# A change to a kernel

A Trainium2 kernel in raw Bass. Each change is traced through the code before it is run; then its result is given, and at the end why.

## The inputs

From the reference program:

~~~python
kernel_name = 'mk_decoder_preln_d1_seqx_r8_92bb44'
~~~

The reference program's inputs, by name, type and shape:

~~~text
x: float32 [8, 256, 256]
ctx_1024: float32 [8, 64, 128]
mask_BxS2_bf1: bool [8, 64]
L0_attn_weight_qkv: float32 [3072, 256]
L0_attn_weight_proj: float32 [256, 2048]
L0_xattn_Wq: float32 [256, 2048]
L0_xattn_Wk: float32 [128, 1024]
L0_xattn_Wv: float32 [128, 1024]
L0_xattn_Wo: float32 [2048, 256]
L0_ffn_gate_kernel: float32 [256, 8]
L0_ffn_w0_kernel: float32 [8, 256, 512]
L0_ffn_w1_kernel: float32 [8, 256, 512]
L0_ffn_wo_kernel: float32 [8, 512, 256]
~~~

## The kernel

This version passes the check below. Parts that the changes do not touch are left out, as marked.

~~~python
import math
from contextlib import ExitStack
import concourse.bass as bass
from concourse import mybir
F32 = mybir.dt.float32
F32R = mybir.dt.float32r
BF16 = mybir.dt.bfloat16
I32 = mybir.dt.int32
U8 = mybir.dt.uint8
ALU = mybir.AluOpType
ACT = mybir.ActivationFunctionType
AX_X = mybir.AxisListType.X
P = 128
# ... lines 14 to 24 left out
def mm3(pe, out, lhsT, rhs, first, last):
    pe.matmul(out, lhsT.hi, rhs.hi, start=first, stop=False, skip_group_check=True)
    pe.matmul(out, lhsT.hi, rhs.lo, start=False, stop=False, skip_group_check=True)
    return pe.matmul(out, lhsT.lo, rhs.hi, start=False, stop=last, skip_group_check=True)
class Common:
    pass
class Banks:
    def __init__(self):
        self.uses, self.at = {}, {}
    def use(self, bank, name):
        order = self.uses.setdefault(bank, [])
        order.append(name)
        self.at[name] = (bank, len(order))
    def bank(self, name):
        return self.at[name][0]
    def count(self, name):
        return self.at[name][1]
def self_attention(nc, cm, w_qkv, w_proj):
    S, HID, NT, D, HC = cm.S, cm.HID, cm.NT, P, cm.HC
    NH = w_proj.shape[1]
    NKV = (w_qkv.shape[2] // D - NH) // 2
    QPG = NH // NKV
    PAIRS, TP, TT = cm.PAIRS, cm.TP, cm.TT
    SCALE = float(D) ** -0.5
    UNITS = 2 * NH
    GROUPS = UNITS // QPG
# ... lines 51 to 54 left out
    x_all, ident, bank = cm.x_all, cm.ident, cm.bank
    hole, wide, high_end = cm.Room(cm, "a", cm.Z_AT, cm.KEEP_AT), cm.Room(cm, "a", cm.W_AT + 16384, cm.WO_AT), \
        cm.Room(cm, "a", cm.WO_AT + 4096, cm.END)
# ... lines 58 to 70 left out
    WqkvT = wide.split("WqkvT", [P, HC, (NH + 2 * NKV) * D])
    WprojT = wide.split("WprojT", [P, NH, HID])
# ... lines 73 to 75 left out
    stage = cm.Room(cm, "a", high_end.at, cm.END).tile("stage", [P, 6, 1024])
    v = high_end.split("v", [P, TT, NKV * D])
    oT = high_end.split("oT", [P, QPG, 2, P])
    xnT = high_end.split("xnT", [P, HC, TP])
# ... lines 80 to 86 left out
    part = {n: WqkvT[:, :, at] for n, at in zip(("k", "q0", "v", "q1", "q2", "q3"), qkv)}
    part.update({"p%d" % i: WprojT[:, at, :] for i, at in enumerate(proj)})
    view = {n: w_qkv[:, :, at] for n, at in zip(("k", "q0", "v", "q1", "q2", "q3"), qkv)}
    view.update({"p%d" % i: w_proj[:, at, :] for i, at in enumerate(proj)})
    slots = [stage[:, i, :] for i in range(6)] + \
            [cm.WqT[:].rearrange("p h k -> p (h k)")[:, i * 1024:(i + 1) * 1024] for i in range(4)]
    staged = {n: slots[i].rearrange("p (a b) -> p a b", a=part[n].hi.shape[1]) for i, n in enumerate(PIECES)}
    split_at = {0: "q1", 3: "p0", 5: "q2", 9: "p1", 13: "q3", 17: "p2", 21: "p3"}
    full = {n: sem("full_" + n) for n in ("q", "t", "s0", "s1", "o0", "o1", "y0")}
# ... lines 96 to 106 left out
    first = [(("xt", 0, 0), "q"), (("xt", 0, 1), "t"), (("k", 0, 0), "o0"), (("q", 0, 0, 0), "o1"),
             (("q", 0, 0, 1), "y0"), (("q", 0, 0, 2), "q")]
# ... lines 109 to 174 left out
    with nc.Block() as block:
        @block.sync
        def _(sp):
            sp.dma_start(x_all[:, 0:TT, :], x_v[:, 0:TT, :]).then_inc(x_loaded, 16)
            for n in PIECES:
                sp.dma_start(staged[n], view[n]).then_inc(w_loaded[n], 16)
            sp.dma_start(x_all[:, TT:, :], x_v[:, TT:, :]).then_inc(x_rest_loaded, 16)
            sp.wait_ge(w_lo, len(PIECES))
            cm.load_cross_inputs(sp)
            sp.wait_ge(nobody_made, 2)
            sp.dma_start(cm.slots.rearrange("(n p) r -> p n r", p=P),
                         nobody[:].unsqueeze(1).to_broadcast([P, cm.slots.shape[0] // P, cm.ROW]))\
                .then_inc(cm.cleared, 16)
            sp.dma_start(cm.out[NT * P:, :], nobody[:, 0:HID]).then_inc(cm.cleared, 16)
            last = ("xt", PAIRS - 1, 1)
            sp.wait_ge(full[banks.bank(last)], banks.count(last))
            cm.load_cross_keys(sp)
        @block.gpsimd
        def _(pool):
# ... lines 194 to 206 left out
            pool.iota(nobody[:, HID:HID + 1].bitcast(I32), pattern=[[0, 1]], base=NT * P, channel_multiplier=1)\
# ... lines 208 to 213 left out
            for s in range(2, ALL + 2):
                u = s - 2
                pool.wait_ge(rinv_ready, u + 1)
                for i, (a, b) in enumerate(((0, P), (P, CW))):
# ... lines 218 to 223 left out
        def _(act):
            def high(name):
# ... lines 226 to 230 left out
                act.wait_ge(full[n], banks.count(name))
# ... lines 232 to 235 left out
            def exponential(u):
                act.wait_ge(masked_ready, 2 * (u + 1))
                if u >= 3:
                    act.wait_ge(full["t"], banks.count(("t", u - 3)))
                for i, (a, b) in enumerate(((0, P), (P, CW))):
# ... lines 241 to 249 left out
            for name, _ in first[3:]:
# ... lines 251 to 267 left out
        def _(dve):
# ... lines 269 to 314 left out
            for name, _ in first[3:]:
                low(name)
            dve.wait_ge(mask_made, 3)
            for s in range(STEPS):
# ... lines 319 to 323 left out
                if s < ALL:
                    n = banks.bank(("s", s))
                    dve.wait_ge(full[n], banks.count(("s", s)))
                    for i, (a, b) in enumerate(((0, P), (P, CW))):
# ... lines 328 to 354 left out
        def _(pe):
# ... lines 356 to 367 left out
            def fill(name):
# ... lines 369 to 375 left out
                elif what == "v":
                    t = name[2]
                    for c in range(HC):
                        ins = mm3(pe, bank[n][:], xnT[:, c, t * P:(t + 1) * P], WqkvT[:, c, V_AT:Q_AT],
                                  c == 0, c == HC - 1)
                else:
                    col = K_AT + name[2] * D if what == "k" else Q_AT + (QPG * name[2] + name[3]) * D
                    for c in range(HC):
                        ins = mm3(pe, bank[n][:], WqkvT[:, c, col:col + D], xnT[:, c, :], c == 0, c == HC - 1)
                ins.then_inc(full[n], 1)
            def scores(u):
# ... lines 387 to 394 left out
                mm3(pe, bank[n][:, P:CW], qT[:, i, b * S + P:b * S + S], kT[:, g, b * S:b * S + S],
                    True, True).then_inc(full[n], 1)
            def transposes(u):
# ... lines 398 to 401 left out
                ins.then_inc(full["t"], 1)
            def values(G):
                p, g, b, _ = unit(G * QPG)
# ... lines 405 to 410 left out
                mm3(pe, bank["o0"][:], vg[:, 2 * b, :], pT[:, 0, :, :].view("p h q -> p (h q)"), True, True)\
                    .then_inc(full["o0"], 1)
                wait_free(("o", G, 1))
                mm3(pe, bank["o1"][:], vg[:, 2 * b, :], pT[:, 1, :, :].view("p h q -> p (h q)"), True, False)
                mm3(pe, bank["o1"][:], vg[:, 2 * b + 1, :], pT[:, 2, :, :].view("p h q -> p (h q)"), False, True)\
                    .then_inc(full["o1"], 1)
            def project(G, i):
                p, g, b, _ = unit(G * QPG)
# ... lines 419 to 425 left out
                for t in range(2):
                    ins = mm3(pe, y[:, t * HID:(t + 1) * HID], oT[:, i, t, :], WprojT[:, h, :],
# ... lines 428 to 439 left out
            for name, _ in first[3:]:
# ... lines 441 to 467 left out
class Order:
    def __init__(self):
        self.at, self.last, self.counts = {}, {}, {}
    def use(self, bank, name, who):
        full, half, free = self.counts.get(bank, (0, 0, 0))
        self.counts[bank] = (full + 1, half + (who == "both"), free + (who != ""))
        self.at[name] = (bank, who, self.counts[bank], self.last.get(bank))
        self.last[bank] = name
    def bank(self, name):
        return self.at[name][0]
    def who(self, name):
        return self.at[name][1]
    def full(self, name):
        return self.at[name][2][0]
# ... lines 482 to 493 left out
def cross_and_experts(nc, cm, mask, Wq, Wk, Wv, Wo, gate, w0, w1, we):
    HID, NT, HC, PAIRS, TP, TT, S = cm.HID, cm.NT, cm.HC, cm.PAIRS, cm.TP, cm.TT, cm.S
    D = P
# ... lines 497 to 503 left out
    NM = NH // 4 * HC
    x_all, ident, bank, slots, out = cm.x_all, cm.ident, cm.bank, cm.slots, cm.out
# ... lines 506 to 508 left out
    ROW = cm.ROW
    ID, WEIGHT = HID, HID + 1
# ... lines 511 to 517 left out
    GROUPS = [(p * TT, TT) for p in range(PAIRS - 1)] + [(NT - TT, TT // 2), (NT - TT // 2, TT // 2)]
    GL = len(GROUPS) - 1
    group_of = {first + i: g for g, (first, n) in enumerate(GROUPS) for i in range(n)}
    def sem(name):
        return cm.sems.enter_context(nc.semaphore("b_" + name))
    def room(at, end):
        return cm.Room(cm, "b", at, end)
    w_room = room(cm.W_AT + 16384, cm.WO_AT)
    wo = w_room.tile("wo", [P, NH, HID])
    VWs = w_room.split("VWs", [P, NG, 2 * HID])
    M = w_room.split("M", [P, HC, 2, NH, S2])
    VW = w_room.split("VW", [P, NG, 2, HID])
    wo_room = room(cm.WO_AT + 4096, cm.PT_HI_AT)
# ... lines 531 to 533 left out
    xnT = wo_room.split("xnT", [P, HC, TP])
    pT_lo = wo_room.tile("pT_lo", [P, 2, NJ, P], F32R)
    pT = Split(room(cm.PT_HI_AT, cm.XN_AT).tile("pT_hi", [P, 2, NJ, P], F32R), pT_lo)
    xn = room(cm.XN_AT, cm.PROB_AT).tile("xn", [P, TT, HID])
    prob = room(cm.PROB_AT, cm.END).tile("prob", [P, 2, NH * S2])
    early = room(cm.PROB_AT, cm.END)
    keep = early.tile("keep", [P, PAIRS * KP])
    share = early.tile("share", [P, P])
    small = room(cm.SMALL_AT, cm.W_AT)
    bias_at = small.at
    bias = small.tile("bias", [P, PAIRS * KP], F32R)
    share_r = small.tile("share_r", [P, P], F32R)
    rowmax = small.tile("rowmax", [P, 2, NH])
    rowsum = small.tile("rowsum", [P, 2, NH])
    rinv = small.tile("rinv", [P, 2, NH])
    ln_stats = small.tile("ln_stats", [P, TT, 6])
    ln_mv = small.tile("ln_mv", [P, TT, 2])
    ln_var = small.tile("ln_var", [P, TT])
    ln_rstd = small.tile("ln_rstd", [P, TT])
    minus_half = small.tile("minus_half", [P, TT])
    g_stats = small.tile("g_stats", [P, TT, 6])
    g_mv = small.tile("g_mv", [P, TT, 2])
    g_var = small.tile("g_var", [P, TT])
    g_rstd = small.tile("g_rstd", [P, TT])
    g_shift = small.tile("g_shift", [P, TT])
    gate_w = small.tile("gate", [P, HC, E])
    experts = small.tile("experts", [P, TT, E])
    onehot = small.tile("onehot", [P, 2, TT, E])
    taken = small.tile("taken", [P, NT, E], BF16)
    sofar = small.tile("sofar", [P, E], BF16)
    sums = small.tile("sums", [P, E])
    earlier = small.tile("earlier", [P, P], BF16)
    ones = small.tile("ones", [P, P], BF16)
    top = small.tile("top", [P, 2, TT])
    chosen = small.tile("chosen", [P, TT])
    gap = small.tile("gap", [P, TT])
    gap_plus = small.tile("gap_plus", [P, TT])
    second = small.tile("second", [P, TT])
    pos = small.tile("pos", [P, 2, TT])
    pos_i = small.tile("pos_i", [P, len(GROUPS), 2, TT], I32)
    small = room(max(cm.KEEP_AT, small.at), cm.W_AT)
    logits = small.tile("logits", [P, TT, E])
    work = small.tile("work", [P, TT, E])
    pair_bytes = TT * HID * 4
    packed_bytes = TT * ROW * 4
    zone_z = room(cm.Z_AT, cm.SMALL_AT).tile("packed_z", [P, TT, ROW])
    zone_x = room(0, packed_bytes).tile("packed_x", [P, TT, ROW])
    zone_y = room(packed_bytes, 2 * packed_bytes).tile("packed_y", [P, TT, ROW])
# ... lines 582 to 590 stand in the diff
    before = late.tile("before", [P, E, E])
    tiles_cmp = late.tile("tiles_cmp", [P, E, NT])
    tile_sums = late.tile("tile_sums", [P, E, E])
    tiles = late.tile("tiles", [P, E])
    start_of = late.tile("start_of", [P, E])
    end_of = late.tile("end_of", [P, E])
    base = late.tile("base", [P, E])
    table = room(cm.X_AT + 2 * pair_bytes, cm.X_AT + 3 * pair_bytes)
    begun = table.tile("begun", [P, TILES, E])
    passed = table.tile("passed", [P, TILES, E])
    place = table.tile("place", [P, TILES, E])
    late = room(bias_at, bias_at + 2048)
    expert_of = late.tile("expert_of", [P, TILES], I32)
    row_of = late.tile("row_of", [P, TILES], I32)
    expert_f = late.tile("expert_f", [P, TILES])
    row_f = late.tile("row_f", [P, TILES])
    W_all = room(cm.W_AT, cm.WO_AT).tile("W", [P, 2 * E, 2, HC * MLP], F32R)
    W = Split(W_all[:, :, 0, :], W_all[:, :, 1, :])
    We = room(cm.WO_AT, cm.PT_HI_AT).tile("We", [P, E, MC, HID])
    rows = room(cm.Z_AT, cm.SMALL_AT).tile("rows", [P, ROWBUFS, ROW])
    loop = room(cm.PT_HI_AT, cm.XN_AT)
    xT = loop.split("xT", [P, 2, HC, P])
    y = loop.tile("y", [P, 2, HID])
    interT = room(cm.PROB_AT + 4096, cm.END).tile("interT", [P, 2, MC, P])
    loop = room(cm.X_AT, cm.IDENT_AT)
    sil = loop.tile("sil", [P, 2, MLP])
    inter = loop.tile("inter", [P, 2, MLP])
    full = {n: sem("full_" + n) for n in bank}
    half = {n: sem("half_" + n) for n in bank if n != "y0"}
    free = {n: sem("free_" + n) for n in bank if n != "y0"}
    wo_loaded, wv_loaded, gate_loaded = sem("wo_loaded"), sem("wv_loaded"), sem("gate_loaded")
    consts = sem("consts")
    mask_ready, share_ready = sem("mask_ready"), sem("share_ready")
    ctx_masked = sem("ctx_masked")
    stats_done, var_ready, rstd_ready, xn_ready = sem("stats_done"), sem("var_ready"), sem("rstd_ready"), sem("xn_ready")
    max_ready, shifted, exp_done = sem("max_ready"), sem("shifted"), sem("exp_done")
    sum_ready, rinv_ready, prob_ready = sem("sum_ready"), sem("rinv_ready"), sem("prob_ready")
    VW_moved = [sem("VW_moved0"), sem("VW_moved1")]
    y_done = full["y0"]
    y_added = sem("y_added")
    g_stats_done, g_var_ready, g_rstd_ready = sem("g_stats_done"), sem("g_var_ready"), sem("g_rstd_ready")
    g_shift_ready, rows_packed, rows_again = sem("g_shift_ready"), sem("rows_packed"), sem("rows_again")
    x_stored, ids_ready = sem("x_stored"), sem("ids_ready")
    routed, taken_ready, gap_ready, gap_exp = sem("routed"), sem("taken_ready"), sem("gap_ready"), sem("gap_exp")
    first_weight, second_weight, pos_ready = sem("first_weight"), sem("second_weight"), sem("pos_ready")
    sofar_ready = sem("sofar_ready")
    scattered = [sem("scattered%d" % g) for g in range(len(GROUPS))]
# ... lines 638 to 646 left out
    start = [("k", 0, 0), ("k", 0, 1), ("v", 0, 0), ("v", 0, 1)] + [("m", 0, i) for i in range(NM)] + \
            [("xt", 0, c) for c in range(HC)] + [("vw", 0, g) for g in range(NG)]
    def fills_at(p, t, part):
        fills = []
        if p + 1 < PAIRS:
            fills = [(name[0], p + 1) + name[1:] for name in {
                (0, 0): [("k", 0)], (0, 1): [("k", 1)], (1, 0): [("v", 0)], (1, 1): [("v", 1)],
                (2, 0): [("vw", g) for g in range(3)], (2, 1): [("vw", g) for g in range(3, NG)],
                (3, 0): [("xt", c) for c in range(HC)] + [("m", i) for i in range(3)],
                (3, 1): [("m", i) for i in range(3, NM)]}[t, part]]
        if 1 <= p < PAIRS and t == 2:
            fills = [("rt", p - 1, c) for c in range(HC)] + fills if part == 0 else fills + [("gate", p - 1, 0)]
        if 2 <= p < PAIRS and (t, part) == (0, 1):
            fills = fills + [("rank", p - 2, 0)]
        if (p, t, part) == (PAIRS - 1, 3, 0):
            fills = fills + [("rank", GL - 2, 0)]
        if (p, t) == (PAIRS, 0):
            fills = [("rt", GL - 1, 0)] if part == 0 else [("gate", GL - 1, 0)]
        if (p, t) == (PAIRS, 1):
            fills = [("rank", GL - 1, 0)] if part == 0 else \
                [("rt", GL, 0), ("gate", GL, 0), ("rank", GL, 0), ("count", GL, 0)]
        return fills
    def packs_at(p, t):
        return p - 1 if 1 <= p < PAIRS and t == 1 else GL - 1 if (p, t) == (PAIRS - 1, 3) else None
    def picks_at(p, t):
        if 1 <= p < PAIRS - 1 and t == 3:
            return p - 1
        return {(PAIRS - 1, 2): GL - 2, (PAIRS, 0): GL - 1}.get((p, t))
    def places_at(p, t):
        if 2 <= p < PAIRS and t == 0:
            return p - 2
        return GL - 2 if (p, t) == (PAIRS - 1, 3) else None
    def second_at(p, t):
        return p - 2 if 2 <= p < PAIRS and t == 1 else None
    def again_by(g):
        return sum(n for (_, n), (_, b) in zip(GROUPS[:g + 1], packed) if b is not None)
# ... lines 683 to 687 left out
    READER = {"k": "act", "v": "act", "rt": "act", "gate": "act", "rank": "dve", "count": "dve"}
    order = Order()
    def use_fill(name, banks, i):
        order.use(banks[i % len(banks)], name, READER.get(name[0], "both"))
    for i, name in enumerate(start):
        use_fill(name, ("q", "t", "s0", "s1", "o0", "o1", "y1"), i)
    for p, t in SLOTS:
        if p < PAIRS:
            for j in range(2):
                order.use((("q", "t"), ("s0", "s1"))[t % 2][j], ("s", p, t, j), "")
        if earlier_tile(p, t, 2):
            order.use("y0", ("y",) + tuple(earlier_tile(p, t, 2)), "")
        for i, name in enumerate(fills_at(p, t, 0) + fills_at(p, t, 1)):
            use_fill(name, ROT[t % 2], i)
        if earlier_tile(p, t, 1):
            for j in range(2):
                order.use(("o0", "o1")[j], ("t",) + tuple(earlier_tile(p, t, 1)) + (j,), "both")
    def dst_of(name):
        what, i = name[0], name[2]
        b = bank[order.bank(name)][:]
# ... lines 708 to 711 left out
        if what == "m":
            h, c = 4 * (i // HC), i % HC
# ... lines 714 to 720 left out
        n = GROUPS[g][1]
        if what == "rt":
            if n < TT:
                return rowsT[g][:].rearrange("p c n -> p (c n)"), b
            return rowsT[g][:, i, :], b
        if what == "gate":
            return logits[:, 0:n, :], b[:, 0:n * E].rearrange("p (t e) -> p t e", e=E)
    def count(q, j, c=0):
        return j + c if q is None else q * UNROLL + (j + c)
    def wait(eng, sem, q, j, c):
        if q is not None or j + c > 0:
            eng.wait_ge(sem, count(q, j, c))
    def wait_added(eng, q, j, c):
        if q is not None:
            eng.wait_ge(row_added, q * 16 * UNROLL + 16 * (j + c))
        elif j + c > 0:
            eng.wait_ge(row_added, 16 * (j + c))
    def all_tiles(eng, run):
        for j in range(PEEL):
            run(None, j)
        with eng.Fori(0, (TILES - PEEL - UNROLL) // UNROLL) as q:
            for j in range(PEEL, PEEL + UNROLL):
                run(q, j)
        for j in range(TILES - UNROLL, TILES):
            run(None, j)
    with nc.Block() as block:
        @block.sync
        def _(sp):
            sp.dma_start(wv[:], Wv).then_inc(wv_loaded, 16)
            sp.dma_start(wo[:], Wo.rearrange("(h p) n -> p h n", p=P)).then_inc(wo_loaded, 16)
            sp.dma_start(gate_w[:], gate.rearrange("(c p) e -> p c e", p=P)).then_inc(gate_loaded, 16)
            def move(p, b):
                for src, dst in ((VWs.hi, VW.hi), (VWs.lo, VW.lo)):
                    for h in range(2):
                        sp.dma_start(dst[h * S2:(h + 1) * S2, :, b, :].bitcast(F32),
                                     src[b * S2:(b + 1) * S2, :, h * HID:(h + 1) * HID].bitcast(F32))\
                            .then_inc(VW_moved[b], 16)
            def store_x(g):
                first, n = GROUPS[g]
                sp.wait_ge(y_added, first + n)
                if g > 0:
                    sp.wait_ge(x_stored, 16 * g)
                sp.dma_start(out[first * P:(first + n) * P, :].rearrange("(t p) k -> p t k", p=P),
                             x_all[:, first:first + n, :]).then_inc(x_stored, 16)
            for p in range(PAIRS):
                for g in range(NG):
                    at = ("vw", p, g)
                    sp.wait_ge(free[order.bank(at)], order.free(at))
                for b in range(2):
                    if p > 0:
                        sp.wait_ge(y_done, TT * (p - 1) + 2 * b + 2)
                    move(p, b)
                if p > 0:
# ... lines 774 to 779 stand in the diff
            def load_rows(q, j):
                wait_added(sp, q, j, 1 - ROWBUFS)
                at = sp.value_load(row_of[0:1, bass.ds(count(q, j), 1)], min_val=0, max_val=EMPTY)
                sp.dma_start(rows[:, j % ROWBUFS, :], slots[bass.ds(at, P), :]).then_inc(rows_loaded[j % ROWBUFS], 16)
            all_tiles(sp, load_rows)
            sp.wait_ge(row_added, 16 * TILES)
        @block.gpsimd
        def _(pool):
            pool.memset(minus_half[:], -0.5).then_inc(consts, 1)
            pool.memset(share[:], 1.0 / P).then_inc(consts, 1)
            pool.wait_ge(consts, 2)
            def power(p):
                pool.wait_ge(var_ready, p + 1)
                pool.tensor_tensor(ln_rstd[:], ln_var[:], minus_half[:], ALU.pow).then_inc(rstd_ready, 1)
            def group_power(g):
                n = GROUPS[g][1]
                if g > 0:
                    pool.wait_ge(rows_packed, sum(m for _, m in GROUPS[:g]))
                pool.wait_ge(g_var_ready, g + 1)
                pool.tensor_tensor(g_rstd[:, 0:n], g_var[:, 0:n], minus_half[:, 0:n], ALU.pow).then_inc(g_rstd_ready, 1)
            def ids(g):
                first, n = GROUPS[g]
                if g == 0:
                    pool.wait_ge(cm.cleared, 32)
                if g == 1:
                    pool.wait_ge(full[order.bank(("gate", 0, 0))], order.full(("gate", 0, 0)))
                if g == 2:
                    pool.wait_ge(scattered[0], 16 * 2 * TT)
                    pool.wait_ge(full[order.bank(("gate", 1, 0))], order.full(("gate", 1, 0)))
# ... lines 809 to 816 stand in the diff
                                  channel_multiplier=1).then_inc(ids_ready, 1)
            ids_by = [sum((a is not None) + (b is not None) for a, b in packed[:g + 1]) for g in range(len(GROUPS))]
            def scatter(g, k):
                first, n = GROUPS[g]
                if k == 0:
                    pool.wait_ge(pos_ready, g + 1)
                    pool.wait_ge(ids_ready, ids_by[g])
                    pool.wait_ge(first_weight, g + 1)
                    pool.wait_ge(rows_packed, first + n)
                else:
                    pool.wait_ge(second_weight, g + 1)
                    if packed[g][1] is not None:
                        pool.wait_ge(rows_again, again_by(g))
                rows_of = packed[g][k] if packed[g][k] is not None else packed[g][0]
                for t in range(n):
                    pool.indirect_dma_start(slots[:, :], bass.IndirectOffsetOnAxis(pos_i[:, g, k, t:t + 1], 0),
                                            rows_of[:, t, :], None).then_inc(scattered[g], 16)
            power(0)
            pool.memset(ones[:], 1.0).then_inc(consts, 1)
            for e in range(E):
                pool.memset(experts[:, :, e:e + 1], float(e)).then_inc(consts, 1)
            pool.wait_ge(consts, E + 3)
            pool.affine_select(earlier[:], ones[:], pattern=[[1, P]], base=-1, channel_multiplier=-1,
                               compare_op=ALU.is_ge, fill=0.0).then_inc(consts, 1)
            ids(0)
            for p, t in SLOTS:
                q = p * TT + t
                if (p, t) == (2, 0):
                    ids(1)
                if (p, t) == (3, 0):
                    ids(2)
                if (p, t) == (3, 1):
                    group_power(2)
                    pool.iota(before[:], pattern=[[1, E], [-1, E]], base=0, channel_multiplier=0,
                              allow_small_or_imprecise_dtypes=True).then_inc(late_consts, 1)
                    pool.iota(numbers[:], pattern=[[1, TILES]], base=0, channel_multiplier=0,
                              allow_small_or_imprecise_dtypes=True).then_inc(late_consts, 1)
                    pool.iota(steps_of[:], pattern=[[0, E], [P, NT]], base=0, channel_multiplier=0,
                              allow_small_or_imprecise_dtypes=True).then_inc(late_consts, 1)
                    pool.wait_ge(late_consts, 3)
                    pool.memset(steps_of[:, :, 0:1], -1.0).then_inc(late_consts, 1)
                elif packs_at(p, t) is not None:
                    if packs_at(p, t) == GL - 1:
                        ids(GL - 1)
                    group_power(packs_at(p, t))
                if p < PAIRS:
                    pool.wait_ge(rinv_ready, q + 1)
                    pr = prob[:, t % 2, :].rearrange("p (h s) -> p h s", s=S2)
                    pool.tensor_tensor(pr, pr, rinv[:, t % 2, :].unsqueeze(2).to_broadcast([P, NH, S2]), ALU.mult)\
                        .then_inc(prob_ready, 1)
                if t == 1 and p + 1 < PAIRS:
                    power(p + 1)
                if places_at(p, t) is not None:
                    scatter(places_at(p, t), 0)
                    if packed[places_at(p, t)][1] is not None:
                        scatter(places_at(p, t), 1)
                if second_at(p, t) is not None:
                    scatter(second_at(p, t), 1)
            ids(GL)
            group_power(GL)
            for g in (GL - 1, GL):
                for k in range(2):
                    scatter(g, k)
            pool.wait_ge(x_stored, 16 * len(GROUPS))
            for j in range(TILES):
                pool.wait_ge(y_copied, j + 1)
                wait_added(pool, None, j, 0)
                pool.indirect_dma_start(out[:, :],
                                        bass.IndirectOffsetOnAxis(rows[:, j % ROWBUFS, ID:ID + 1].bitcast(I32), 0),
                                        y[:, j % 2, :], None, compute_op=ALU.add).then_inc(row_added, 16)
        @block.scalar
        def _(act):
            def high(name):
                n, who = order.bank(name), order.who(name)
                if who == "dve":
                    return
                dst, src = dst_of(name)
# ... lines 894 to 903 stand in the diff
                act.activation(dst.hi if who == "both" else dst, src, ACT.Copy)\
                    .then_inc(half[n] if who == "both" else free[n], 1)
            def pack(g):
                first, n = GROUPS[g]
                if g == 0:
                    act.wait_ge(cm.cleared, 32)
                if g == 2:
                    act.wait_ge(scattered[0], 16 * 2 * TT)
                if g == 3:
                    act.wait_ge(scattered[1], 16 * 2 * TT)
                act.wait_ge(g_shift_ready, g + 1)
                for rows_of, done in zip(packed[g], (rows_packed, rows_again)):
                    if rows_of is not None:
                        for i in range(n):
                            act.activation(rows_of[:, i, 0:HID], x_all[:, first + i, :], ACT.Identity,
                                           scale=g_rstd[:, i:i + 1], bias=g_shift[:, i:i + 1]).then_inc(done, 1)
            def pack_again(g):
                first, n = GROUPS[g]
                for i in range(n):
                    act.wait_ge(rows_packed, first + i + 1)
                    act.activation(packed[g][1][:, i, 0:HID], packed[g][0][:, i, 0:HID], ACT.Copy).then_inc(rows_again, 1)
            def exp_gap(g):
                n = GROUPS[g][1]
                act.wait_ge(gap_ready, g + 1)
                act.activation(gap[:, 0:n], gap[:, 0:n], ACT.Exp).then_inc(gap_exp, 1)
            def load_w(e):
                for half_of, w in enumerate((w0, w1)):
                    act.dma_start(W.lo[:, 2 * e + half_of, :].bitcast(F32).rearrange("p (c n) -> p c n", c=HC),
                                  w[e].rearrange("(c p) n -> p c n", p=P)).then_inc(w_loaded[e], 16)
            def load_we(e):
                act.dma_start(We[:, e, :, :], we[e].rearrange("(c p) n -> p c n", p=P)).then_inc(we_loaded, 16)
            def split_hi(*of):
                for i in of:
                    act.wait_ge(w_loaded[i // 2], 32)
                    act.activation(W.hi[:, i, :], W.lo[:, i, :].bitcast(F32), ACT.Copy).then_inc(w_hi, 1)
            def tile_highs(p, t):
                if earlier_tile(p, t, 1):
                    for j in range(2):
                        high(("t",) + tuple(earlier_tile(p, t, 1)) + (j,))
            act.wait_ge(consts, 2)
            act.activation(share_r[:], share[:], ACT.Copy).then_inc(share_ready, 1)
            for name in start:
                high(name)
            for p, t in SLOTS:
                if p < PAIRS:
                    act.wait_ge(shifted, 2 * (p * TT + t + 1))
# ... lines 950 to 961 left out
                if (p, t) == (PAIRS, 1):
                    exp_gap(GL - 1)
# ... lines 964 to 967 left out
                    pack_again(GL)
# ... lines 969 to 986 left out
            exp_gap(GL)
# ... lines 988 to 1003 left out
            def copy_hi(q, j):
                act.wait_ge(xt_full, count(q, j, 1))
                act.activation(xT.hi[:, j % 2, :, :].rearrange("p c n -> p (c n)"), bank[XT_BANK][:, 0:HC * P],
# ... lines 1007 to 1010 left out
        def _(dve):
            step = Steps()
            def low(name):
                n = order.bank(name)
                if order.who(name) == "both":
# ... lines 1016 to 1019 left out
                    dve.wait_ge(half[n], order.half(name))
# ... lines 1021 to 1026 left out
            def tile(p, t):
                return x_all[:, p * TT + t, :]
# ... lines 1029 to 1042 left out
            def softmax_shift(p, t):
                q, heads = p * TT + t, NH // 2
                for j in range(2):
                    n = order.bank(("s", p, t, j))
                    dve.wait_ge(full[n], order.full(("s", p, t, j)))
# ... lines 1048 to 1050 left out
                if earlier_tile(p, t, 2):
                    for j in range(2):
                        at = ("t",) + tuple(earlier_tile(p, t, 2)) + (j,)
                        dve.wait_ge(full[order.bank(at)], order.full(at))
                for j in range(2):
                    n = order.bank(("s", p, t, j))
# ... lines 1057 to 1069 left out
            def residual(p, t):
                n = order.bank(("y", p, t))
                dve.wait_ge(full[n], order.full(("y", p, t)))
                dve.tensor_tensor(tile(p, t), bank[n][:, 0:HID], tile(p, t), ALU.add).then_inc(y_added, 1)
            def group_stats(p, t):
                q = p * TT + t
                g = group_of[q]
                first, n = GROUPS[g]
# ... lines 1078 to 1085 left out
            def group_shift(g):
                n = GROUPS[g][1]
# ... lines 1088 to 1090 left out
            def pack(g):
                first, n = GROUPS[g]
                dve.wait_ge(g_rstd_ready, g + 1)
                for i in range(n):
                    dve.tensor_scalar(packed[g][0][:, i, 0:HID], x_all[:, first + i, :], g_mv[:, i, 0:1],
                                      g_rstd[:, i:i + 1], ALU.subtract, ALU.mult).then_inc(rows_packed, 1)
            def pick_two(g):
                first, n = GROUPS[g]
# ... lines 1099 to 1101 left out
                at = ("gate", g, 0)
                dve.wait_ge(free[order.bank(at)], order.free(at))
# ... lines 1104 to 1119 left out
                        dve.scalar_tensor_tensor(lg, hot[:, 0, :, :], NEVER, lg, ALU.mult, ALU.add)\
                            .then_inc(routed, step.one())
                        dve.wait_ge(routed, step.n)
                dve.tensor_tensor(taken[:, first:first + n, :], hot[:, 0, :, :], hot[:, 1, :, :], ALU.add)\
                    .then_inc(taken_ready, 1)
                dve.tensor_tensor(gap[:, 0:n], top[:, 1, 0:n], top[:, 0, 0:n], ALU.subtract).then_inc(gap_ready, 1)
            def place_rows(g):
                first, n = GROUPS[g]
                hot, slot = onehot[:, :, 0:n, :], work[:, 0:n, :]
                b = bank[order.bank(("rank", g, 0))]
                placed = free[order.bank(("rank", g, 0))]
                dve.wait_ge(gap_exp, g + 1)
                dve.tensor_scalar(gap_plus[:, 0:n], gap[:, 0:n], 1.0, None, ALU.add).then_inc(routed, step.one())
                dve.wait_ge(full[order.bank(("rank", g, 0))], order.full(("rank", g, 0)))
                dve.scalar_tensor_tensor(slot, experts[:, 0:n, :], float(REGION),
                                         b[:, 0:n * E].rearrange("p (t e) -> p t e", e=E),
                                         ALU.mult, ALU.add).then_inc(placed, 1)
                dve.wait_ge(routed, step.n)
                dve.reciprocal(packed[g][0][:, :, WEIGHT], gap_plus[:, 0:n]).then_inc(first_weight, 1)
                dve.wait_ge(placed, order.free(("rank", g, 0)))
                dve.tensor_tensor(hot, slot.unsqueeze(1).to_broadcast([P, 2, n, E]), hot, ALU.mult)\
                    .then_inc(routed, step.one())
                dve.wait_ge(first_weight, g + 1)
                if packed[g][1] is not None:
                    dve.tensor_tensor(packed[g][1][:, :, WEIGHT], gap[:, 0:n], packed[g][0][:, :, WEIGHT], ALU.mult)\
                        .then_inc(second_weight, 1)
                else:
                    dve.tensor_tensor(second[:, 0:n], gap[:, 0:n], packed[g][0][:, :, WEIGHT], ALU.mult)\
                        .then_inc(routed, step.one())
                dve.wait_ge(routed, step.n)
                dve.tensor_reduce(pos[:, :, 0:n], hot, AX_X, ALU.add).then_inc(routed, step.one())
                dve.wait_ge(routed, step.n)
                dve.tensor_copy(pos_i[:, g, :, 0:n], pos[:, :, 0:n]).then_inc(pos_ready, 1)
                if g < GL:
                    dve.tensor_reduce(sums[:], taken[:, first:first + n, :].rearrange("p t e -> p e t"), AX_X, ALU.add)\
                        .then_inc(routed, step.one())
                    dve.wait_ge(routed, step.n)
                    if g == 0:
                        dve.tensor_copy(sofar[:], sums[:]).then_inc(sofar_ready, 1)
                    else:
                        dve.wait_ge(sofar_ready, g)
                        dve.tensor_tensor(sofar[:], sofar[:], sums[:], ALU.add).then_inc(sofar_ready, 1)
            def weigh_again(g):
                dve.wait_ge(scattered[g], 16 * TT)
                dve.tensor_copy(packed[g][0][:, :, WEIGHT], second[:]).then_inc(second_weight, 1)
            def tile_table():
                at = ("count", GL, 0)
                n = order.bank(at)
                dve.wait_ge(late_consts, 4)
                dve.tensor_scalar(before[:], before[:], 0.0, None, ALU.is_gt).then_inc(routed, step.one())
                dve.wait_ge(full[n], order.full(at))
                dve.tensor_tensor(tiles_cmp[:], bank[n][:, 0:E].unsqueeze(2).to_broadcast([P, E, NT]),
                                  steps_of[:], ALU.is_gt).then_inc(free[n], 1)
                dve.wait_ge(free[n], order.free(at))
                dve.tensor_reduce(tiles[:], tiles_cmp[:], AX_X, ALU.add).then_inc(routed, step.one())
                dve.wait_ge(routed, step.n)
                dve.tensor_tensor(tile_sums[:], tiles[:].unsqueeze(1).to_broadcast([P, E, E]), before[:], ALU.mult)\
                    .then_inc(routed, step.one())
                dve.wait_ge(routed, step.n)
                dve.tensor_reduce(start_of[:], tile_sums[:], AX_X, ALU.add).then_inc(routed, step.one())
                dve.wait_ge(routed, step.n)
                dve.tensor_tensor(end_of[:], start_of[:], tiles[:], ALU.add).then_inc(routed, step.one())
                dve.scalar_tensor_tensor(base[:], experts[:, 0, :], float(REGION // P), start_of[:], ALU.mult, ALU.subtract)\
                    .then_inc(routed, step.one())
                by_tile = numbers[:].unsqueeze(2).to_broadcast([P, TILES, E])
                dve.tensor_tensor(begun[:], start_of[:].unsqueeze(1).to_broadcast([P, TILES, E]), by_tile, ALU.is_le)\
                    .then_inc(routed, step.one())
                dve.wait_ge(routed, step.n)
                dve.tensor_tensor(passed[:], end_of[:].unsqueeze(1).to_broadcast([P, TILES, E]), by_tile, ALU.is_le)\
                    .then_inc(routed, step.one())
                dve.tensor_tensor(place[:], base[:].unsqueeze(1).to_broadcast([P, TILES, E]), by_tile, ALU.add)\
                    .then_inc(routed, step.one())
                dve.wait_ge(routed, step.n)
                dve.tensor_reduce(expert_f[:], passed[:], AX_X, ALU.add).then_inc(routed, step.one())
                dve.tensor_tensor(begun[:], begun[:], passed[:], ALU.subtract).then_inc(routed, step.one())
                dve.wait_ge(routed, step.n)
                dve.tensor_scalar(expert_of[:], expert_f[:], float(E - 1), None, ALU.min).then_inc(table_ready, 1)
                dve.scalar_tensor_tensor(place[:], place[:], float(-EMPTY // P), begun[:], ALU.add, ALU.mult)\
                    .then_inc(routed, step.one())
                dve.wait_ge(routed, step.n)
                dve.tensor_reduce(row_f[:], place[:], AX_X, ALU.add).then_inc(routed, step.one())
                dve.wait_ge(routed, step.n)
                dve.tensor_scalar(row_of[:], row_f[:], float(P), float(EMPTY), ALU.mult, ALU.add).then_inc(table_ready, 1)
            def tile_lows(p, t):
                if earlier_tile(p, t, 1):
                    for j in range(2):
                        low(("t",) + tuple(earlier_tile(p, t, 1)) + (j,))
            dve.wait_ge(cm.cross_loaded, 16 * 4)
            dve.tensor_copy(keep[:], keep_u8[:]).then_inc(mask_ready, 1)
            dve.wait_ge(mask_ready, 1)
            dve.tensor_tensor(ctxT[:], ctxT[:], keep[:], ALU.mult).then_inc(ctx_masked, 1)
            layer_norm_stats(0)
            mean_and_variance(0)
            dve.tensor_scalar(bias[:], keep[:], -1.0, -NEG, ALU.add, ALU.mult).then_inc(mask_ready, 1)
            normalize(0)
            for name in start:
                low(name)
# ... lines 1217 to 1250 left out
            pack(GL)
            place_rows(GL - 1)
            pick_two(GL)
            place_rows(GL)
# ... lines 1255 to 1257 left out
            def copy_lo(q, j):
                dve.wait_ge(xt_hi, count(q, j, 1))
                dve.tensor_tensor(xT.lo[:, j % 2, :, :].rearrange("p c n -> p (c n)"), bank[XT_BANK][:, 0:HC * P],
                                  xT.hi[:, j % 2, :, :].rearrange("p c n -> p (c n)").bitcast(F32),
                                  ALU.subtract).then_inc(xt_lo, 1)
            def copy_y(q, j):
                dve.wait_ge(y_full, count(q, j, 1))
                wait_added(dve, q, j, -1)
                dve.tensor_scalar(y[:, j % 2, :], bank[Y_BANK][:, 0:HID], rows[:, j % ROWBUFS, WEIGHT:WEIGHT + 1],
# ... lines 1267 to 1283 left out
        def _(pe):
            def wait_free(name):
                prior = order.before(name)
# ... lines 1287 to 1292 left out
                else:
                    pe.wait_ge(free[order.bank(prior)], order.free(prior))
            def copied(name):
                pe.wait_ge(free[order.bank(name)], order.free(name))
            def fill(name):
                what, p, i = name
                n = order.bank(name)
# ... lines 1300 to 1313 left out
                elif what == "m":
# ... lines 1315 to 1317 left out
                    for j in range(4):
                        h, c = 4 * (i // HC) + j, i % HC
# ... lines 1320 to 1329 left out
                elif what == "rt":
                    ins = transpose_rows(p, i, bank[n])
                elif what == "gate":
# ... lines 1333 to 1337 left out
                ins.then_inc(full[n], 1)
            def transpose_rows(g, i, b):
                first, n = GROUPS[g]
                pe.wait_ge(rows_packed, first + n)
                for c in ((i,) if n == TT else range(HC)):
                    for t in range(n):
                        at = (c * n + t) * P if n < TT else t * P
                        ins = pe.transpose(b[:, at:at + P], packed[g][0][:, t, c * P:(c + 1) * P], ident[:])
                return ins
            def gate_logits(g, b):
                n = GROUPS[g][1]
                for c in range(HC if n == TT else 1):
                    copied(("rt", g, c))
                if g == 0:
                    pe.wait_ge(gate_loaded, 16)
                for t in range(n):
                    for c in range(HC):
                        ins = pe.matmul(b[:, t * E:(t + 1) * E], rowsT[g][:, c, t * P:(t + 1) * P], gate_w[:, c, :],
                                        start=c == 0, stop=c == HC - 1, skip_group_check=True)
                return ins
            def ranks(g, b):
                first, n = GROUPS[g]
# ... lines 1360 to 1373 left out
            def counts(b):
                first, n = GROUPS[GL]
# ... lines 1376 to 1380 left out
            def scores(p, t):
# ... lines 1382 to 1384 left out
                if t == 0:
                    for c in range(HC):
# ... lines 1387 to 1390 left out
                for j in range(2):
                    n = order.bank(("s", p, t, j))
                    wait_free(("s", p, t, j))
                    for c in range(HC):
# ... lines 1395 to 1398 left out
                    pe.matmul(bank[n][:].rearrange("p (h s) -> p h s", s=S2), share_r[:], masked,
                              start=False, stop=True, skip_group_check=True).then_inc(full[n], 1)
            def transposes(p, t):
                pe.wait_ge(prob_ready, p * TT + t + 1)
                for j in range(2):
                    n = order.bank(("t", p, t, j))
# ... lines 1405 to 1408 left out
                    ins.then_inc(full[n], 1)
            def outputs(p, t):
                b = t // 2
                n = order.bank(("y", p, t))
# ... lines 1413 to 1417 left out
                for j in range(NJ):
                    ins = mm3(pe, bank[n][:, 0:HID], pT[:, t % 2, j, :], VW[:, j, b, :], j == 0, j == NJ - 1)
                ins.then_inc(full[n], 1)
# ... lines 1421 to 1436 left out
            def xt(q, j):
# ... lines 1438 to 1440 left out
                for c in range(HC):
# ... lines 1442 to 1446 left out
            def hidden(q, j, e, half_of, banks, done):
                for c in range(HC):
                    w = Split(*[a[:, bass.ds(e * 2 + half_of, 1), c * MLP:(c + 1) * MLP]
                                .rearrange("p a n -> p (a n)") for a in (W.hi, W.lo)])
                    ins = mm3(pe, bank[banks[j % 2]][:], xT[:, j % 2, c, :], w, c == 0, c == HC - 1)
# ... lines 1452 to 1458 left out
            def outputs_of(q, j, e):
                pe.wait_ge(it_copied, count(q, j, 1))
                wait(pe, y_copied, q, j, 0)
                for m in range(MC):
                    w = We[:, bass.ds(e, 1), m, :].rearrange("p a n -> p (a n)")
                    ins = pe.matmul(bank[Y_BANK][:, 0:HID], interT[:, j % 2, m, :], w,
# ... lines 1465 to 1487 left out
class Room:
    def __init__(self, cm, prefix, at, end):
        self.cm, self.prefix, self.at, self.end = cm, prefix, at, end
    def tile(self, name, shape, dt=F32):
        size = (2 if dt is BF16 else 1 if dt is U8 else 4) * math.prod(shape[1:])
        made = self.cm.nc.alloc_sbuf_tensor_at(self.prefix + "_" + name, shape, dt, offset=BASE + self.at)
        self.at += -(-size // 32) * 32
        assert self.at <= self.end, (name, self.at, self.end)
        return made
    def split(self, name, shape):
        return Split(self.tile(name + "_hi", shape, F32R), self.tile(name + "_lo", shape, F32R))
def decoder_layer(nc, x, ctx_in, mask, w_qkv, w_proj, Wq, Wk, Wv, Wo, gate, w0, w1, wo, out):
    cm = Common()
    cm.nc, cm.Room = nc, Room
    cm.x, cm.out = x, out
    cm.B, cm.S, cm.HID = x.shape
    cm.HC = cm.HID // P
    cm.NT = cm.B * cm.S // P
    cm.PAIRS = cm.B // 2
    cm.TP = 2 * cm.S
    cm.TT = cm.TP // P
    cm.ROW = cm.HID + 2
    E, tokens = w0.shape[0], cm.NT * P
    packed = cm.TT * cm.ROW * 4
    cm.X_AT = 64
    cm.IDENT_AT = cm.X_AT + cm.NT * cm.HID * 4
    cm.CTX_AT = cm.IDENT_AT + P * 4
    cm.Z_AT = cm.CTX_AT + cm.PAIRS * P * 4
    cm.SMALL_AT = cm.Z_AT + packed
    cm.W_AT = 28512
    cm.KEEP_AT = cm.W_AT - cm.PAIRS * P
    cm.WO_AT = cm.W_AT + 131072
    cm.PT_HI_AT = cm.WO_AT + 32768
    cm.XN_AT = cm.PT_HI_AT + 8192
    cm.PROB_AT = cm.XN_AT + 4096
    cm.END = cm.PROB_AT + 8192
    with ExitStack() as ctx:
        cm.sems = ctx
        cm.bank = {n: ctx.enter_context(nc.psum_tensor("bank_" + n, [P, 512], F32))
                   for n in ("q", "t", "s0", "s1", "o0", "o1", "y0", "y1")}
        cm.x_all = Room(cm, "x", cm.X_AT, cm.IDENT_AT).tile("all", [P, cm.NT, cm.HID])
        cm.ident = Room(cm, "x", cm.IDENT_AT, cm.CTX_AT).tile("ident", [P, P])
        cm.slots = nc.dram_tensor("slots", [E * tokens + P, cm.ROW], F32).ap()
        cross_width = cm.PAIRS * 2 * mask.shape[1]
        cm.WqT = Room(cm, "x", cm.W_AT, cm.WO_AT).tile("WqT", [P, Wq.shape[1], cm.HID])
        cm.wk = Room(cm, "x", cm.WO_AT, cm.END).tile("wk", [P, Wk.shape[1]])
        cm.ctxT = Room(cm, "x", cm.CTX_AT, cm.Z_AT).tile("ctxT", [P, cross_width])
        cm.keep_u8 = Room(cm, "x", cm.KEEP_AT, cm.W_AT).tile("keep_u8", [P, cross_width], U8)
        cm.cross_loaded = ctx.enter_context(nc.semaphore("cross_loaded"))
        cm.cleared = ctx.enter_context(nc.semaphore("cleared"))
# ... lines 1538 to 1543 left out
        cm.load_cross_inputs, cm.load_cross_keys = load_cross_inputs, load_cross_keys
        self_attention(nc, cm, w_qkv, w_proj)
        cross_and_experts(nc, cm, mask, Wq, Wk, Wv, Wo, gate, w0, w1, wo)
# ... lines 1547 to 1565 left out
def kernel(**inputs):
# ... lines 1567 to 1573 left out
    for name in _INS:
# ... lines 1575 to 1578 left out
        args.append(nc.dram_tensor(f"in_{name}_dram", a.shape, _mybir.dt.from_np(a.dtype), kind="ExternalInput").ap())
    for i, (shape, dtype) in enumerate(_OUTS):
        dt = _mybir.dt.from_np(_np.dtype(dtype))
        args.append(nc.dram_tensor(f"out_{i}_dram", shape, dt, kind="ExternalOutput").ap())
# ... lines 1583 to 1585 left out
~~~

## The check

Each version is built for the chip and then run in the instruction-level simulator with its race detector on. The run must end, and the outputs must be finite and agree with the reference within bounds. A version can fail by a data race, a semaphore race, a deadlock, NaN or inf, wrong values, a read of memory that it has not written, or a refusal by the build. The simulator fills memory that was never written with NaN and refuses most reads of bytes that still belong to an earlier tile.

## Change 1, to the kernel above

~~~diff
--- before.py
+++ after.py
@@ -582,9 +582,9 @@
     zone_n = room(cm.XN_AT, cm.END).tile("packed_n", [P, TT, ROW])
     packed = [(zone_z, None), (zone_x, None), (zone_z, zone_y),
               (zone_x[:, 0:2, :], zone_x[:, 2:4, :]), (zone_n[:, 0:2, :], zone_n[:, 2:4, :])]
-    rowsT = [room(cm.X_AT + first * HID * 4, cm.IDENT_AT).tile("rowsT%d" % g, [P, HC, n * P])
-             for g, (first, n) in enumerate(GROUPS[:GL])]
-    rowsT.append(room(cm.PROB_AT + 64, cm.END).tile("rowsT%d" % GL, [P, HC, GROUPS[GL][1] * P]))
+    rowsT_at = [cm.X_AT, cm.X_AT + pair_bytes, cm.XN_AT, cm.XN_AT, cm.PROB_AT + 64]
+    rowsT = [room(at, cm.END).tile("rowsT%d" % g, [P, HC, n * P])
+             for g, (at, (_, n)) in enumerate(zip(rowsT_at, GROUPS))]
     late = room(cm.CTX_AT, cm.Z_AT)
     steps_of = late.tile("steps_of", [P, E, NT])
     numbers = late.tile("numbers", [P, TILES])
@@ -774,6 +774,7 @@
                     store_x(p - 1)
             for g in (GL - 1, GL):
                 store_x(g)
+            sp.wait_ge(x_stored, 16 * len(GROUPS))
             sp.wait_ge(table_ready, 2)
             for g, (_, n) in enumerate(GROUPS):
                 sp.wait_ge(scattered[g], 16 * 2 * n)
@@ -809,8 +810,8 @@
                 if g == GL - 1:
                     pool.wait_ge(scattered[1], 16 * 2 * TT)
                 if g == GL:
-                    last = ("t", PAIRS - 1, TT - 2, 1)
-                    pool.wait_ge(full[order.bank(last)], order.full(last))
+                    for last in (("t", PAIRS - 1, TT - 2, 1), ("gate", GL - 1, 0)):
+                        pool.wait_ge(full[order.bank(last)], order.full(last))
                 for rows_of in packed[g]:
                     if rows_of is not None:
                         pool.iota(rows_of[:, :, ID].bitcast(I32), pattern=[[P, n]], base=first * P,
@@ -894,10 +895,8 @@
                 if name[0] == "vw" and name[1] > 0 and name[2] == 0:
                     for moved in VW_moved:
                         act.wait_ge(moved, 64 * name[1])
-                if name[0] == "rt" and name[1] < GL and name[2] == 0:
+                if name[0] == "rt" and name[1] < 2 and name[2] == 0:
                     act.wait_ge(x_stored, 16 * (name[1] + 1))
-                    if packed[name[1]][1] is not None:
-                        act.wait_ge(rows_again, again_by(name[1]))
                 if name[0] == "gate" and name[1] > 0:
                     act.wait_ge(taken_ready, name[1])
                 act.wait_ge(full[n], order.full(name))
~~~

### Trace

1. The hunks.
- Hunk 1: `rowsT[g]` is placed by `rowsT_at`. Groups 0, 1 and 4 keep their offsets; groups 2 and 3 move from `x_all` to `cm.XN_AT`, where `xn` and `zone_n` are also allocated.
- Hunk 2: SP gains `wait_ge(x_stored, 16 * len(GROUPS))` after the last `store_x`.
- Hunk 3: `ids(GL)` on Pool also waits on `full` of `("gate", GL - 1, 0)`.
- Hunk 4: `high` on ACT waits on `x_stored` only for groups 0 and 1; the `rows_again` wait is removed.

2. Sizes. `packed` has five entries, so `len(GROUPS)` = PAIRS + 1 = 5, PAIRS = 4, GL = 4. The halves `0:2`, `2:4` give TT = 4, NT = 16. `xn` is `[P, TT, HID]` in 4096 bytes, so HID is at most 256. With HID = 256: IDENT_AT = 16448, CTX_AT = 16960, Z_AT = 19008, SMALL_AT = 23136, below W_AT = 28512, which fits. Then HC = 2, ROW = 258, `pair_bytes` = 4096, `packed_bytes` = 4128. GROUPS = (0,4), (4,4), (8,4), (12,2), (14,2).

3. Bytes relative to XN_AT. `xn` 0..4095, `prob` from 4096, `zone_n` 0..4127. New `rowsT[2]` is 2 × 512 × 4 = 4096 bytes, 0..4095, exactly `xn`. New `rowsT[3]` is 2048 bytes, 0..2047. `rowsT[4]` is 4160..6207, unchanged. END lies 12288 above XN_AT, so the `Room` assert holds. Offsets 64 and 4160 equal the old `X_AT + first * HID * 4` for groups 0 and 1. The writer is ACT `activation` from PSUM to SBUF and the reader is a matmul stationary operand in SBUF, both legal.

4. Does `rowsT[2]` collide with `xn`? `fills_at(3, 2, 0)` issues `("rt", 2, c)`. The last users of `xn` are `normalize(3)` on DVE and the PE fills `("xt", 3, c)` at slot (2, 3); their bodies are left out, and the use of `xn` follows from the names. The ACT write waits `act.wait_ge(full[n], order.full(name))` for the `rt` fill, which PE issues at (3, 2), after the `xt` fills. The Trainium skill, "PSUM — Partial Sum Buffer", states that matmuls start and complete in program order, so the transposes reading `xn` have finished. Those transposes follow `xn_ready`. No pair 4 exists (`p + 1 < PAIRS` fails), so `xn` is not touched again. Closed by the `full[n]` wait.

5. `rowsT[3]` over `rowsT[2]`. PE reads `rowsT[2]` in `gate_logits(2)` at (3, 2, part 1). `("rt", 3, 0)` is filled at (4, 0, part 0), later in the PE stream, and ACT waits on its `full` count before writing 0..2047. The ACT writes of `rowsT[2]` precede `copied(("rt", 2, c))` on PE, so write-after-write is ordered by the same chain. `gate_logits(3)` runs `copied(("rt", 3, 0))` and reads only bytes that `high` wrote whole through `rearrange("p c n -> p (c n)")`.

6. `zone_n` over `rowsT[3]`, the Pool writer. `packed[4]` is `zone_n[:, 0:2, :]` (bytes 0..2063) and `zone_n[:, 2:4, :]` (2064..4127). The iota writes column ID at bytes 1024, 2056, 3088, 4120; the first lies in `rowsT[3]`. Hunk 3 makes it wait for `full` of `("gate", 3, 0)`, the last PE read of `rowsT[3]`. This writer is ordered.

7. Does that wait close a cycle? `("gate", 3, 0)` needs `rows_packed` ≥ 14, which needs `group_power(3)`, issued by Pool at (3, 3) before `ids(GL)`. The ACT copy of `("rt", 3, 0)` now has fewer waits. Nothing printed makes gate 3 depend on `ids(GL)` or `group_power(GL)`.

8. The other writers of `zone_n`. DVE `pack(GL)` writes `packed[4][0][:, i, 0:HID]`, bytes 0..1023 and 1032..2055, over `rowsT[3]`. It starts with `dve.wait_ge(g_rstd_ready, g + 1)`, value 5. The fifth increment comes from `group_power(GL)`, which Pool issues after `ids(GL)`, hence after the new wait has passed. So the chain is gate 3 complete, Pool wait, `g_rstd_ready` = 5, DVE write. `pack_again(GL)` on ACT writes 2064 upward, over old `rowsT[2]` bytes, after `rows_packed` ≥ 15, further along the same chain; gate 2 precedes gate 3 on PE. `place_rows(GL)` writes the WEIGHT columns later on DVE, behind the same wait. Each writer inherits the order from hunk 3.

9. The removed `x_stored` waits for groups 2 and 3 (values 48 and 64). They protected `x_all` tiles 8..13 from being overwritten by `rowsT` while `store_x` read them. Those writes have left `x_all`. What else leaned on them? `begun`, `passed` and `place` sit at X_AT + 8192..12287, tiles 8..11, read by `store_x(2)`. `tile_table` on DVE writes them and prints no `x_stored` wait. Before the change the order ran store 2, ACT `("rt", 2, 0)`, PE gate 2, DVE `pick_two(2)`. That link is gone. Is there another?

10. Searching for it. `zone_y` spans 4128..8255, so its last 64... corrected: X_AT + 8192 = 8256, so `zone_y` ends just below tile 8 and needs no order with store 2. For the table: the printed waits on `x_stored` are SP's chain in `store_x`, ACT up to 32, and Pool's `wait_ge(x_stored, 16 * len(GROUPS))`, which comes after the last scatters and has no path to `tile_table`. `store_x(3)` waits `x_stored` ≥ 48, but only SP and its later DMAs learn that. SP issues `move(3, b)` before `store_x(2)`, so `VW_moved` says nothing of store 2. The new SP wait of hunk 2 stands before `table_ready`, yet it holds back SP alone and not the DVE writes. No printed line orders `dve.tensor_tensor(begun[:], ...)`, at byte 8256, after the DMA read of tile 8.

11. The unseen lines. The call of `tile_table` and its neighbours (1255 to 1257), the DVE slot loop (1217 to 1250) and ACT 950 to 1003 are left out; a wait on `x_stored` there cannot be seen. On the printed lines the DMA read of `x_all[:, 8:12, :]` and the write of `begun` are unordered. In time the store is issued a pair earlier, so values would most likely stay right, but the detector checks ordering.

12. The removed `rows_again` wait. It kept `rowsT[2]` and `rowsT[3]` from overwriting `x_all` rows that ACT `pack` still read for the second copy. No such overwrite remains. For the table, `pack(2)` reads tiles 8..11; Pool waits `rows_again` in `scatter(2, 1)`, and ACT's later `exp_gap` increments reach DVE through `gap_exp` on a strict FIFO queue, so those reads are covered.

13. Hunk 2. `x_stored` is serialised by `wait_ge(x_stored, 16 * g)`; five stores give 80, which the wait equals. It orders `load_rows` after the stores and cannot hang. The later `sil` and `inter` writes over tiles 0 upward follow `rows_loaded`, so they gain order from it.

14. Weighing. The moves to XN_AT are closed by the `full[n]` waits and by hunk 3, and no cycle or build fault appears. One fault stands: the `tile_table` writes at byte 8256 against the read by `store_x(2)`, whose only printed ordering was the removed `x_stored` ≥ 48 wait. It would be reported on any schedule unless an unseen line waits on `x_stored`. The forecast is a data race.

Verdict before the run: it fails with a data race (chance of passing: 30 in 100).

### Result

The version failed with a data race.

~~~text
RaceCondition: Single-core race (core 0)
WRITE(b_begun_6663) without proper synchronization with prior op READ(x_all_49) that updates b_x_stored to 48, but this WRITE only waited on b_x_stored >= 32. The prior op is SDMA packets on HWDGE queue of SP (qSPDynamicHW) engines 0,1,2,3,4,5,6,7,8,9,10,11,12,13,14,15 (#55 on engine 0).
Prior Instruction I-6762 :  SP DMACopy wait:S[b_x_stored]>=32 out=[dt.float32@out_0_dram_set+262144:[[256, 128], [32768, 4], [1, 256]]] in=[dt.float32@x_all_49_set+2048:[[4096, 128], [256, 4], [1, 256]]] queue=qSPDynamicHW mode=Copy oob_is_err=True cce_op=AluOpType.bypass single_packet=False ant_dge_precooked=True  update:S[b_x_stored]+=16
Current Instruction I-8816 : DVE TensorTensor out=[dt.float32@b_begun_6663_set:[[312, 128], [1, 312]]] in=[dt.float32@b_start_of_6660_set:[[8, 128], [0, 39], [1, 8]], dt.float32@b_numbers_6655_set:[[39, 128], [1, 39], [0, 8]]] op=AluOpType.is_le  update:S[b_routed]++1
~~~

## Trying a fix

Step 10 found this fault: DVE writes `b_begun_6663` knowing only `b_x_stored` >= 32, while SP's DMA of tiles 8 to 11 raises it to 48. DVE must wait for 48 before `begun`; that also covers `passed` and `place`, and `rowsT` keeps its new place.

~~~diff
--- before.py
+++ after.py
@@ -1181,4 +1181,5 @@
                 dve.scalar_tensor_tensor(base[:], experts[:, 0, :], float(REGION // P), start_of[:], ALU.mult, ALU.subtract)\
                     .then_inc(routed, step.one())
+                dve.wait_ge(x_stored, 16 * 3)
                 by_tile = numbers[:].unsqueeze(2).to_broadcast([P, TILES, E])
                 dve.tensor_tensor(begun[:], start_of[:].unsqueeze(1).to_broadcast([P, TILES, E]), by_tile, ALU.is_le)\
~~~

`store_x(2)` brings `x_stored` to 48, and `store_x(3)` waits for 48 first, so no later increment can stand in for it. The store needs `y_added` >= 12 from residuals before `tile_table`, so no cycle should form. The table's 3744 bytes stay within tiles 8 to 11. The second `pack(2)` reads reach DVE through Pool's `rows_again` wait and `g_rstd_ready` = 5. The main remaining risk is a hidden race at `cm.XN_AT`. Chance of passing: 88 in 100.

The patched version passed the check.

The run confirms that the count of 48 on DVE before `begun` removes the race, and that no other fault shows under this check; the patched version was not run on a chip. The patch cures the fault and leaves all four hunks in place. It gives up the freedom of DVE to start `begun` before `store_x(2)` has landed. No run tested a hunk alone, so the extra waits of hunks 2 and 3 are not proven necessary. That the residuals up to tile 11 and `pack(GL)` stand before `tile_table` on DVE rests on left-out lines; the run ended and reported no race.

## Why change 1 failed

In the passing kernel `act.wait_ge(x_stored, 16 * (name[1] + 1))` ran for every group below `GL`, so ACT saw the full count before copying `("rt", 2, 0)`; `copied` on PE, the gate copy and the `free` wait in `pick_two` carried it to DVE. The rule is in the Trainium skill, "DMA: Bandwidth & Descriptors": the DMA engines finish independently, and only the full completion count tells a waiting engine that the whole DMA is done.

On a chip nothing printed holds DVE back; a late store would send table values to `out`. The store is issued much earlier, so actual harm is unsettled (not run).

The trace in hindsight. Steps 9 and 10 decided it, and both hold. The result settles the doubt of step 11: the left-out DVE and ACT lines give this write no `x_stored` value above 32. Step 2 inferred HID = 256 from a fit; the row of 256 in the message confirms it. Step 14 is too narrow where it calls the wait for 48 the only printed ordering: the removed wait for 64 before `("rt", 3, 0)` gave the same order through gate 3 and `pick_two(3)`. Step 4 rested on the left-out bodies of `normalize` and the `xt` fill, and step 12 on left-out ACT lines. The patched version passed the check, so the simulator found no fault in steps 4 to 8 and 12.

To carry over. When a change drops or narrows a wait on a store's semaphore because one overwriter of the source bytes has moved, list every other tile allocated over those bytes and check whether its writer, on any engine, reached that count only through the dropped wait.
